# A change to a kernel

A Trainium2 kernel in Tile for eight cores. Each change is traced through the code before it is run; then its result is given, and at the end why.

## The inputs

From the reference program:

~~~python
kernel_name = 'mk_metaformer_d1_conv_nhwc128_9d13c5'
~~~

The reference program's inputs, by name, type and shape, before any split over the cores:

~~~text
x: bfloat16 [4, 256, 128, 128]
L0_conv_wq: bfloat16 [256, 256]
L0_conv_wk: bfloat16 [256, 256]
L0_conv_wv: bfloat16 [256, 256]
L0_conv_wo: bfloat16 [256, 256]
L0_conv_rq: bfloat16 [16, 16, 128, 128]
L0_conv_rk: bfloat16 [16, 16, 128, 128]
L0_conv_rv: bfloat16 [16, 16, 128, 128]
L0_conv_Gq: bfloat16 [16, 1, 1, 1]
L0_conv_Gk: bfloat16 [16, 1, 1, 1]
L0_conv_Gv1: bfloat16 [16, 1, 1, 1]
L0_conv_Gv2: bfloat16 [16, 1, 1, 1]
L0_ffn_gate_w: bfloat16 [64, 128]
L0_ffn_gate_b: bfloat16 [64]
L0_ffn_weight1: bfloat16 [64, 129, 512]
L0_ffn_weight2: bfloat16 [64, 513, 128]
~~~

## The kernel

This version passes the check below. Parts that the changes do not touch are left out, as marked.

~~~python
import concourse.bass as bass
from concourse import mybir
from concourse.masks import make_identity
dt = mybir.dt
AF = mybir.ActivationFunctionType
ALU = mybir.AluOpType
AX = mybir.AxisListType
GROUPS = [list(range(8))]
CORES = ("core_a", "core_b", "hbm")
def input_shard_spec():
    return {
        "x": (None, None, CORES, None),
        "L0_conv_rq": (None, CORES, None, None),
        "L0_conv_rk": (None, CORES, None, None),
        "L0_conv_rv": (None, CORES, None, None),
        "L0_conv_Gq": (CORES, None, None, None),
        "L0_conv_Gk": (CORES, None, None, None),
        "L0_ffn_weight1": (CORES, None, None),
        "L0_ffn_weight2": (CORES, None, None),
    }
def kernel(tc, ins, outs):
    nc = tc.nc
# ... lines 23 to 25 left out
    ACT, DVE, POOL, PE, SP = nc.scalar, nc.vector, nc.gpsimd, nc.tensor, nc.sync
    rcq = [[nc.dram_tensor(f"rcq{u}_{h}", [8, 2, 16, 1024], bf16) for h in range(2)] for u in range(8)]
    rcvv = [nc.dram_tensor(f"rcvv{u}", [8, 128, 384], bf16) for u in range(8)]
    abd = [nc.dram_tensor(f"abd{k}", [4, 8, 32, 512], bf16) for k in range(8)]
    crd = [nc.dram_tensor(f"crd{n}", [8, 128, 20], f32) for n in range(4)]
    ord_ = {J: nc.dram_tensor(f"ord{J}", [8, 8 * J, 128], f32) for J in (1, 3)}
    def coll(stream, out_ap, in_ap, rearrange=None, repeat=None, ns=15000, sizes=None):
        with tc.collective(replica_groups=GROUPS, shared_outs=[out_ap], sems=1, stream=stream) as cc:
            (recv,) = cc.sems
            inc = cc.remote_dma_broadcast_einops(out_ap, in_ap, remote_sem=recv, rearrange=rearrange, repeat=repeat, sizes=sizes)
            cc.wait_inc(recv, inc, acquire=[out_ap], expected_ns=ns)
    from contextlib import ExitStack
    top = ExitStack()
    cst = top.enter_context(tc.sbuf_pool(name="cst", bufs=1))
    ident = cst.tile([128, 128], bf16, name="ident")
    make_identity(nc, ident[:])
    ACT.preload_act_table_set("natural_log_exp_and_others")
    main = ExitStack()
    big = main.enter_context(tc.sbuf_pool(name="big", bufs=1))
    wk = main.enter_context(tc.sbuf_pool(name="wk", bufs=1))
    ps = main.enter_context(tc.psum_pool(name="ps", bufs=1))
    def WK(tag, bufs, shape, dtype):
        return wk.tile(shape, dtype, tag=tag, bufs=bufs, name=tag)
    HOT = ("nb", "mx", "rz", "rzb", "m28", "df8", "var8", "rs8", "st8")
    def SM(shape, dtype, name):
        return wk.tile(shape, dtype, tag="sm_" + name, bufs=2 if name in HOT else 1, name=name)
    def MISC(shape, dtype, name):
        return ps.tile(shape, dtype, tag="misc", bufs=2, name=name)
    def ACC(name):
        return ps.tile([128, 512], f32, tag="acc", bufs=2, name=name)
    def XT(u, eng=None):
        n, gb = u // 2, u % 2
        xt = WK("xt", 1, [128, 2, 8, 128], bf16)
        (eng or ACT).dma_start(xt[:], x[n, :, :, :].rearrange("(k p) g j -> p k g j", p=128)[:, :, 8 * gb:8 * gb + 8, :])
        return xt
    xts = {0: XT(0, SP)}
    wT = {}
    for nm in ("wq", "wk", "wv", "wo"):
        raw = WK("xr", 1, [128, 2, 256], bf16)
        SP.dma_start(raw[:], ins["L0_conv_" + nm][:, :].rearrange("(m p) c -> p m c", p=128))
        wt = cst.tile([128, 2, 256], bf16, name=nm + "T")
        for kh in range(2):
            pt = MISC([128, 2, 128], bf16, "pt")
            for m in range(2):
                PE.transpose(pt[:, m, :], raw[:, m, kh * 128:(kh + 1) * 128], ident[:])
            if nm in ("wq", "wk"):
                for m in range(2):
                    DVE.tensor_copy(wt[:, kh, :].rearrange("p (h m d c) -> p h m d c", h=2, m=2, d=4)[:, :, m, :, :],
                                    pt[:, m, :].rearrange("p (d h c) -> p h d c", d=4, h=2))
            else:
                DVE.tensor_copy(wt[:, kh, :], pt[:].rearrange("p a b -> p (a b)"))
        wT[nm] = wt
    gv1 = cst.tile([128, 16], f32, name="gv1")
    gv1b = cst.tile([128, 16], bf16, name="gv1b")
    SP.dma_start(gv1b[:], ins["L0_conv_Gv1"][:, :, :, :].rearrange("a b c d -> (a b c d)").partition_broadcast(128))
    DVE.tensor_copy(gv1[:], gv1b[:])
    vs = big.tile([128, 8, 8, 48], bf16, name="vs")
    POOL.memset(vs[:, :, :, 16:32], 0.0)
    def ln_a(st, rows, eps):
        m2 = SM([128, rows], f32, f"m2{rows}")
        df = SM([128, rows], f32, f"df{rows}")
        var = SM([128, rows], f32, f"var{rows}")
        rs = SM([128, rows], f32, f"rs{rows}")
        DVE.tensor_tensor(m2[:], st[:, :, 1], st[:, :, 4], ALU.add)
        DVE.tensor_tensor(df[:], st[:, :, 1], st[:, :, 4], ALU.subtract)
        DVE.tensor_tensor(var[:], st[:, :, 2], st[:, :, 5], ALU.add)
        DVE.tensor_tensor(df[:], df[:], df[:], ALU.mult)
        DVE.tensor_scalar(df[:], df[:], 0.25, eps, op0=ALU.mult, op1=ALU.add)
        DVE.scalar_tensor_tensor(var[:], var[:], 1.0 / 128, df[:], op0=ALU.mult, op1=ALU.add)
        ACT.activation(rs[:], var[:], AF.Ln)
        ACT.activation(rs[:], rs[:], AF.Exp, scale=-0.5)
        return m2, rs
    def ln_b(p, neg):
        m2, rs = p
        if neg:
            DVE.scalar_tensor_tensor(m2[:], m2[:], -0.5, rs[:], op0=ALU.mult, op1=ALU.mult)
        else:
            DVE.tensor_scalar(m2[:], m2[:], 0.5, None, op0=ALU.mult)
    def ln_params(st, rows, eps, neg):
        p = ln_a(st, rows, eps)
        ln_b(p, neg)
        return p
    PS = {}
    def pre_stats(u, part):
        v3 = xts[u][:].rearrange("p k g j -> p (k g) j")
        if part == 0:
            PS[u] = dict(st=SM([128, 16, 6], f32, "st16"))
        st = PS[u]["st"]
        for r in range(8 * part, 8 * part + 8):
            DVE.bn_stats(st[:, r, :], v3[:, r, :])
        if part == 1:
            PS[u]["mr"] = ln_params(st, 16, 1e-6, False)
    def pre_apply(u, part):
        v3 = xts[u][:].rearrange("p k g j -> p (k g) j")
        mean, rs = PS[u]["mr"]
        for r in range(8 * part, 8 * part + 8):
            DVE.tensor_scalar(v3[:, r, :], v3[:, r, :], mean[:, r:r + 1], rs[:, r:r + 1], op0=ALU.subtract, op1=ALU.mult)
    def pre_conv(u, idx):
        h, qk, ck = idx // 4, idx // 2 % 2, idx % 2
        xt = xts[u]
        if idx % 4 == 0:
            PS[u]["qs"] = WK("qs", 2, [128, 2, 4, 8, 32], bf16)
        qs = PS[u]["qs"]
# ... lines 129 to 136 left out
    def pre_v(u, g2):
        xt = xts[u]
        pv = MISC([128, 2, 256], f32, "pv")
        for gg in range(2):
            for kh in range(2):
                PE.matmul(pv[:, gg, :], xt[:, kh, 2 * g2 + gg, :], wT["wv"][:, kh, :], start=kh == 0, stop=kh == 1)
        for gg in range(2):
            o = vs[:, :, 2 * g2 + gg, :].rearrange("w d (h c) -> w d h c", c=16)[:, :, 0:3:2, :]
            i0 = pv[:, gg, :].rearrange("w (d h c) -> w d h c", d=8, h=2)
            i1 = gv1[:].rearrange("w (d h) -> w d h", h=2).unsqueeze(3).to_broadcast([128, 8, 2, 16])
            DVE.tensor_tensor(o, i0, i1, ALU.mult)
    def pre_send(u):
        coll("v", rcvv[u][:, :, :], vs[:].rearrange("w d g c -> w d (g c)"), rearrange="R P S F -> S R P F")
    def pre_ln(u):
        for part in range(2):
            pre_stats(u, part)
        for part in range(2):
            pre_apply(u, part)
    def pre_all(u):
        pre_ln(u)
        for i in range(8):
            pre_conv(u, i)
        for i in range(4):
            pre_v(u, i)
        pre_send(u)
    pre_all(0)
    xts[1] = XT(1, SP)
    gsc_b = cst.tile([128, 2], bf16, name="gsc_b")
    gsc = cst.tile([128, 2], f32, name="gsc")
# ... lines 166 to 170 left out
    for k in range(2):
        t1 = big.tile([128, 4, 4, 8, 32], bf16, tag=f"T1_{k}", bufs=1, name=f"T1_{k}")
        t2 = big.tile([128, 2, 2, 4, 8, 32], bf16, tag=f"T2_{k}", bufs=1, name=f"T2_{k}")
# ... lines 174 to 176 left out
    Rh = [big.tile([128, 2, 32, 128], bf16, tag=f"R{h}", bufs=1, name=f"R{h}") for h in range(2)]
# ... lines 178 to 192 left out
    gv2b = cst.tile([128, 1], bf16, name="gv2b")
    gv2 = cst.tile([128, 1], f32, name="gv2")
    ACT.dma_start(gv2b[:], ins["L0_conv_Gv2"][:, 0, 0, :].unsqueeze(1).to_broadcast([16, 8, 1]))
    DVE.tensor_copy(gv2[:], gv2b[:])
    rvT = big.tile([128, 128, 48], bf16, name="rvT")
# ... lines 198 to 215 left out
    gwT = cst.tile([128, 64], bf16, name="gwT")
    gwr = cst.tile([64, 128], bf16, name="gwr")
# ... lines 218 to 221 left out
    gbb = cst.tile([128, 1], bf16, name="gbb")
    gb_ = cst.tile([128, 1], f32, name="gb_")
# ... lines 224 to 226 left out
    pm16 = cst.tile([128, 1], f32, name="pm16")
    POOL.memset(pm16[0:64, :], 0.0)
    POOL.memset(pm16[64:128, :], 16.0)
    vts, K1s, Es, ABs, lgs = {}, {}, {}, {}, {}
    def load_v(u):
        vt = big.tile([128, 8, 8, 48], bf16, tag="vt", bufs=1, name="vt")
        SP.dma_start(vt[:].rearrange("w s g c -> w s (g c)"), rcvv[u][:, :, :].rearrange("s w f -> w s f"))
        vts[u] = vt
    def loads(k):
# ... lines 236 to 238 left out
        K1 = big.tile([128, 8, 128], bf16, tag="K1", bufs=2, name="K1")
# ... lines 240 to 256 left out
    def k1copy(k):
        K1, K1r = K1s[k]
        DVE.tensor_copy(K1[:].rearrange("p g (a b) -> p a g b", a=4), K1r[:])
    nbs = {}
    def scores(k, jgb):
        h = k % 2
        T1, T2 = Tb[k % 2]
        K1 = K1s[k][0]
        if jgb == 0:
            Es[k] = big.tile([128, 8, 2, 16, 32], bf16, tag="E", bufs=3, name="E")
            nbs[k] = SM([128, 1], f32, "nb")
        E, nb = Es[k], nbs[k]
        sc = ps.tile([128, 2, 512], f32, tag="sc", bufs=2, name="sc")
        for g in range(8):
            for rt in range(2):
                r0 = 64 * rt
                PE.matmul(
                    sc[:, rt, :].rearrange("w (a b i g) -> w a b i g", a=4, b=4, i=4)[:, :, :, :, g],
                    K1[r0:r0 + 64, g, :],
                    T1[r0:r0 + 64, :, :, g, 4 * jgb:4 * jgb + 4].rearrange("p i a b -> p a b i"),
                    start=g == 0, stop=False, skip_group_check=True,
                )
        for jp in range(2):
            for jg in range(4):
                for rt in range(2):
                    r0 = 64 * rt
                    PE.matmul(
                        sc[:, rt, :].rearrange("w (a b i) -> w a b i", a=4, b=4)[:, 2 * jp:2 * jp + 2, jg, :],
                        Rh[h][r0:r0 + 64, jp, 4 * jgb + jg, :],
                        T2[r0:r0 + 64, jp, :, :, :, 4 * jgb + jg].rearrange("p a i g -> p a (i g)"),
                        start=False, stop=jp == 1 and jg == 3, skip_group_check=True,
                    )
        if jgb == 0:
            mx = SM([128, 1], f32, "mx")
            DVE.tensor_reduce(mx[:], sc[:].rearrange("w a b -> w (a b)"), axis=AX.X, op=ALU.max)
            DVE.tensor_scalar(nb[:], mx[:], -1.0 / 16, 12.0, op0=ALU.mult, op1=ALU.add)
        ACT.activation(E[:, jgb, :, :, :].rearrange("w a b c -> w (a b c)"), sc[:].rearrange("w a b -> w (a b)"),
                       AF.Exp, bias=nb[:], scale=1.0 / 16)
    rzs = {}
    def zsum(k):
        E = Es[k]
        rz = SM([128, 2, 32], f32, "rz")
        rzb = SM([128, 2, 32], bf16, "rzb")
        for rt in range(2):
            pz = ACC("pz")
            for jgb in range(8):
                PE.matmul(pz[:], ident[:], E[:, jgb, rt, :, :].rearrange("w a b -> w (a b)"), start=jgb == 0, stop=jgb == 7)
            DVE.tensor_reduce(rz[:, rt, :], pz[:].rearrange("w (a i) -> w i a", a=16), axis=AX.X, op=ALU.add)
        DVE.reciprocal(rz[:], rz[:])
        DVE.tensor_copy(rzb[:], rz[:])
        rzs[k] = rzb
    def norm(k, rt):
        E = Es[k]
        DVE.tensor_tensor(E[:, :, rt, :, :], E[:, :, rt, :, :],
                          rzs[k][:, rt, :].unsqueeze(1).unsqueeze(1).to_broadcast([128, 8, 16, 32]), ALU.mult)
    def ab_tile(u, q):
        vt = vts[u]
        E2 = (Es[2 * u], Es[2 * u + 1])
        if q == 0:
            ABs[u] = WK("ab", 1, [128, 8, 512], bf16)
        AB = ABs[u]
        if q < 4:
            ic = q
            pa = ACC("pa")
            for h in range(2):
                for il in range(2):
                    i = 2 * ic + il
                    ev = E2[h][:, :, i // 4, :, :].rearrange("w jb (a b) ig -> w a jb b ig", a=4)
                    for g2 in range(2):
                        for t in range(4):
                            g8 = 4 * g2 + t
                            PE.matmul(
                                pa[32 * t:32 * t + 32, il * 256 + g2 * 128: il * 256 + (g2 + 1) * 128].rearrange("p (a b c) -> p a b c", a=4, b=8),
                                vt[:, i, g8, 16 * h:16 * h + 32],
                                ev[:, :, :, :, (i % 4) * 8 + g8],
                                start=h == 0 and il == 0 and g2 == 0, stop=h == 1, skip_group_check=True,
                                tile_position=(0, 32 * t),
                            )
            ABC(AB[:, 2 * ic:2 * ic + 2, 0:256], pa[:].rearrange("p (a b) -> p a b", a=2))
        else:
            jc = q - 4
            pb = ACC("pb")
            for h in range(2):
                for jl in range(8):
                    jg = 8 * jc + jl
                    for jq in range(4):
                        PE.matmul(
                            pb[32 * jq:32 * jq + 32, jl * 64:(jl + 1) * 64].rearrange("p (r i) -> p r i", r=2),
                            rvT[:, 32 * jq + jg, 16 * h:16 * h + 32],
                            E2[h][:, jg // 4, :, 4 * jq + jg % 4, :],
                            start=h == 0 and jl == 0, stop=h == 1, skip_group_check=True,
                            tile_position=(0, 32 * jq),
                        )
            ABC(AB[:, :, 256:512].rearrange("p i (j g) -> p i j g", g=8)[:, :, 8 * jc:8 * jc + 8, :],
                pb[:].rearrange("p (j i g) -> p i j g", j=8, i=8))
        if q == 7:
            coll("ab", abd[u][:, :, :, :], AB[:], rearrange="R (t c) S F -> S t R c F", ns=12000, sizes={"t": 4})
    abc_n = [0]
    def ABC(o, i):
        abc_n[0] += 1
        if abc_n[0] % 2:
            ACT.activation(o, i, AF.Copy)
        else:
            DVE.tensor_copy(o, i)
    trs = {}
    def tx(u, m, gh):
        tr = WK("tr", 2, [128, 8, 4, 128], bf16)
        coll("t", tr[:], P[u][m][:, 4 * gh:4 * gh + 4, :], repeat="R p g j -> S p R g j")
        trs[u, m, gh] = tr
    def put(u, m, gh):
        n, gb = u // 2, u % 2
        ov = out[n, m * 128:(m + 1) * 128, :, :].rearrange("p (r q) j -> p r q j", r=8)[:, :, 8 * gb + 4 * gh:8 * gb + 4 * gh + 4, :]
        SP.dma_start(ov, trs[u, m, gh][:])
    P = {}
    def ldx(u, m, eng=ACT):
        n, gb = u // 2, u % 2
        xr = WK("xr", 1, [128, 8, 128], bf16)
        eng.dma_start(xr[:], x[n, m * 128:(m + 1) * 128, 8 * gb:8 * gb + 8, :])
        P[u][("xr", m)] = xr
    def post_load(u, eng=ACT):
        n, gb = u // 2, u % 2
        if gb == 0:
            lgs[n] = big.tile([128, 2048], f32, tag="lg", bufs=1, name="lg")
        P[u] = {}
        ldx(u, 0, eng)
        ABr = WK("ab", 1, [128, 2, 4, 512], bf16)
        for k in range(2):
            eng.dma_start(ABr[:, k, :, :], abd[u][:, 4 * k:4 * k + 4, :, :].rearrange("t s c f -> (s c) t f"))
        P[u]["ab"] = ABr
    def wo(u, m, gh):
        p = P[u]
        if gh == 0:
            p[m] = WK("tb", 2, [128, 8, 128], bf16)
        xr, ABr, tb = p[("xr", m)], p["ab"], p[m]
        pw = MISC([128, 4, 128], f32, "pw")
        PE.matmul(pw[:].rearrange("p a b -> p (a b)"), ident[:], xr[:, 4 * gh:4 * gh + 4, :].rearrange("p a b -> p (a b)"),
                  start=True, stop=False)
        for k in range(2):
            PE.matmul(pw[:], wT["wo"][:, k, m * 128:(m + 1) * 128], ABr[:, k, :, gh * 128:(gh + 1) * 128], start=False, stop=False)
        for k in range(2):
            PE.matmul(
                pw[:].rearrange("p g (q j) -> p g q j", q=4), wT["wo"][:, k, m * 128:(m + 1) * 128],
                ABr[:, k, :, 256:512].rearrange("p q (j g) -> p g q j", g=8)[:, 4 * gh:4 * gh + 4, :, :],
                start=False, stop=k == 1)
        ACT.activation(tb[:, 4 * gh:4 * gh + 4, :], pw[:], AF.Copy)
        if (m, gh) == (0, 1):
            ldx(u, 1)
    def pstats(u, m):
        st = SM([128, 8, 6], f32, "st8")
        for r in range(8):
            DVE.bn_stats(st[:, r, :], P[u][m][:, r, :])
        P[u][("mr", m)] = ln_a(st, 8, 1e-5)
    def papply(u, m):
        ln_b(P[u][("mr", m)], True)
        nm, rs = P[u][("mr", m)]
        ln = WK("ln", 2, [128, 8, 128], bf16)
        for r in range(8):
            ACT.activation(ln[:, r, :], P[u][m][:, r, :], AF.Identity, scale=rs[:, r:r + 1], bias=nm[:, r:r + 1])
        P[u][("ln", m)] = ln
    def gate(u, m, gq):
        ln = P[u][("ln", m)]
        lT = WK("lT", 2, [128, 512], bf16)
        pt = MISC([128, 4, 128], bf16, "pt")
        for a in range(4):
            PE.transpose(pt[:, a, :], ln[:, 4 * gq + a, :], ident[:])
        DVE.tensor_copy(lT[:], pt[:].rearrange("p a b -> p (a b)"))
        P[u][("lT", m, gq)] = lT
    def gate2(u, m, gq):
        lg = lgs[u // 2]
        lT = P[u][("lT", m, gq)]
        pl = MISC([128, 512], f32, "pl")
        PE.matmul(pl[64 * m:64 * m + 64, :], gwT[:], lT[:], start=True, stop=True, tile_position=(0, 64 * m))
        c0 = (u % 2) * 1024 + gq * 512
        ACT.activation(lg[64 * m:64 * m + 64, c0:c0 + 512], pl[64 * m:64 * m + 64, :], AF.Identity, bias=gb_[64 * m:64 * m + 64, :])
    def cand(n):
        lg = lgs[n]
        meta = SM([128, 20], f32, "meta")
        ix = SM([128, 8], dt.uint32, "ix")
        DVE.max(meta[:, 0:8], lg[:])
        DVE.max_index(ix[:], meta[:, 0:8], lg[:])
        ng = SM([128, 1], f32, "ng")
        DVE.tensor_scalar(ng[:], meta[:, 0:1], -1.0, None, op0=ALU.mult)
        se = SM([128, 2], f32, "se")
        for z in range(2):
            junk = WK("xr", 1, [128, 1024], bf16)
            ACT.activation(junk[:], lg[:, 1024 * z:1024 * z + 1024], AF.Exp, bias=ng[:], accum_out=se[:, z:z + 1])
        DVE.tensor_tensor(meta[:, 16:17], se[:, 0:1], se[:, 1:2], ALU.add)
        lo = SM([128, 8], dt.uint32, "lo")
        hi = SM([128, 8], dt.uint32, "hi")
        DVE.tensor_scalar(lo[:], ix[:], 127, None, op0=ALU.bitwise_and)
        DVE.tensor_scalar(hi[:], ix[:], 7, None, op0=ALU.logical_shift_right)
        lof = SM([128, 8], f32, "lof")
        hif = SM([128, 8], f32, "hif")
        DVE.tensor_copy(lof[:], lo[:])
        DVE.tensor_copy(hif[:], hi[:])
        tmp = SM([128, 8], f32, "tmp")
        DVE.tensor_scalar(tmp[:], pm16[:].to_broadcast([128, 8]), 1024.0, None, op0=ALU.mult)
        DVE.tensor_tensor(tmp[:], tmp[:], hif[:], ALU.add)
        DVE.scalar_tensor_tensor(meta[:, 8:16], lof[:], 128.0, tmp[:], op0=ALU.mult, op1=ALU.add)
        DVE.memset(meta[:, 17:20], 0.0)
        coll("cand", crd[n][:, :, :], meta[:], repeat="R p f -> S R p f", ns=8000)
    io = cst.tile([128, 128], f32, name="io")
    POOL.iota(io[:], [[1, 128]], base=0, channel_multiplier=0, allow_small_or_imprecise_dtypes=True)
    toks = cst.tile([128, 4, 4], f32, name="toks")
    prob = cst.tile([128, 4, 4], f32, name="prob")
    W, F = {}, {}
    def cand_load(n):
        lm = W[n]["lm"]
        for hf in range(2):
            SP.dma_start(lm[64 * hf:64 * hf + 64, :, :], crd[n][:, :, :].rearrange("r (m e) f -> e (r m) f", m=2))
    def merge_a(n):
        lm, Lc, Tk = W[n]["lm"], W[n]["Lc"], W[n]["Tk"]
        DVE.tensor_copy(Lc[:].rearrange("p (a k) -> p a k", k=8), lm[:, :, 0:8])
        v8, pos, posf, ngm = CA(8, f32), CA(8, dt.uint32), CA(8, f32), CA(1, f32)
        DVE.max(v8, Lc[:])
        DVE.max_index(pos, v8, Lc[:])
        DVE.tensor_copy(posf, pos)
        DVE.tensor_scalar(ngm, v8[:, 0:1], -1.0, None, op0=ALU.mult)
        ew, p8 = CA(16, f32), CA(8, f32)
        ACT.activation(ew, lm[:, :, 0], AF.Exp, bias=ngm)
        ACT.activation(p8, v8, AF.Exp, bias=ngm)
        for r in range(8):
            DVE.tensor_scalar(Tk[:, 16 * r:16 * r + 16].rearrange("p (a k) -> p a k", k=8), lm[:, 2 * r:2 * r + 2, 8:16],
                              16.0 * r, None, op0=ALU.add)
        F[n] = dict(posf=posf, ew=ew, p8=p8)
    def merge_b(n):
        lm, Lc, Tk = W[n]["lm"], W[n]["Lc"], W[n]["Tk"]
        posf, ew, p8 = (F[n][x_] for x_ in ("posf", "ew", "p8"))
        t8, tot = CA(8, f32), CA(1, f32)
        for k in range(8):
            DVE.scalar_tensor_tensor(Lc[:], io[:], posf[:, k:k + 1], Tk[:], op0=ALU.is_equal, op1=ALU.mult, accum_out=t8[:, k:k + 1])
        DVE.scalar_tensor_tensor(ew, ew, 1.0, lm[:, :, 16], op0=ALU.mult, op1=ALU.mult, accum_out=tot)
        DVE.reciprocal(tot, tot)
        for hf in range(2):
            q = slice(64 * hf, 64 * hf + 64)
            DVE.tensor_copy(toks[q, n, :], t8[q, hf::2])
            DVE.tensor_scalar(prob[q, n, :], p8[q, hf::2], tot[q, :], None, op0=ALU.mult)
        gii = CA(4, dt.uint32)
        DVE.tensor_scalar(gii, toks[:, n, :], 32768.0 * n, None, op0=ALU.add)
        F[n]["gii"] = gii
    def ffn_weights():
        i1, i2 = ins["L0_ffn_weight1"], ins["L0_ffn_weight2"]
        w1 = big.tile([128, 8, 512], bf16, tag="T1_0", bufs=1, name="w1")
        w2 = big.tile([128, 8, 4, 128], bf16, tag="T2_0", bufs=1, name="w2")
        w1b = big.tile([1, 8, 640], bf16, tag="R0", bufs=1, name="w1b")
        SP.dma_start(w1[:], i1[:, 0:128, :].rearrange("e d h -> d e h"))
        for e in range(8):
            SP.dma_start(w2[:, e, :, :], i2[e, 0:512, :].rearrange("(c p) o -> p c o", p=128))
        SP.dma_start(w1b[:, :, 0:512], i1[:, 128:129, :].rearrange("e d h -> d e h"))
        SP.dma_start(w1b[:, :, 512:640], i2[:, 512:513, :].rearrange("e d o -> d e o"))
        W.update(w1=w1, w2=w2, w1b=w1b)
    ones = cst.tile([1, 4], bf16, name="ones")
    DVE.memset(ones[:], 1.0)
    onec = cst.tile([128, 1], bf16, name="onec")
    DVE.memset(onec[:], 1.0)
    pmask = cst.tile([128, 8], bf16, name="pmask")
    pid = nc.vector.partition_id()
    pm2 = cst.tile([128, 64], bf16, name="pm2")
    DVE.tensor_tensor(pm2[:], ident[:, 0:64], ident[:, 64:128], ALU.add)
    DVE.tensor_copy(pmask[:], pm2[:, bass.ds(pid * 8, 8)])
    def fbuf(n):
        if n < 2:
            return big.tile([128, 4096], bf16, tag="T1_1" if n == 0 else "T2_1", bufs=1, name=f"fb{n}")
        return big.tile([128, 8192], bf16, tag="E", bufs=3, name=f"fb{n}")
    def CA(cols, dtype, parts=128):
        e = cols if dtype == bf16 else 2 * cols
        o = W["ca"]
        W["ca"] = o + (e + 1) // 2 * 2
        v = W["c"][0:parts, o:o + e]
        return v if dtype == bf16 else v.bitcast(dtype)
    def consts():
        c = big.tile([128, 8192], bf16, tag="R1", bufs=1, name="fc")
        W.update(c=c, ca=384)
        for n in range(4):
            W[n] = dict(lm=CA(320, f32).rearrange("p (a b) -> p a b", b=20), Lc=CA(128, f32), Tk=CA(128, f32),
                        osb=CA(128, f32))
        idf = c[:, 0:256].bitcast(f32)
        make_identity(nc, idf)
        tri = c[:, 256:384]
        POOL.memset(tri, 1.0)
        POOL.affine_select(tri, tri, pattern=[[1, 128]], compare_op=ALU.is_gt, fill=0.0, base=0, channel_multiplier=-1)
        W.update(idf=idf, tri=tri)
    rows = out[:, :, :, :].rearrange("n o i j -> (n o i) j")
    def SCP(name):
        return ps.tile([128, 2, 512], f32, tag="sc", bufs=2, name=name)
    def fb_alloc(n):
        fb = fbuf(n)
        F[n].update(fb=fb, Tr=fb[:, 0:512].rearrange("p (c d) -> p c d", c=4))
    def gat(n):
        for c in range(4):
            POOL.indirect_dma_start(out=F[n]["Tr"][:, c, :], out_offset=None, in_=rows,
                                    in_offset=bass.IndirectOffsetOnAxis(ap=F[n]["gii"][:, c:c + 1], axis=0))
    def eqs(n):
        fb = F[n]["fb"]
        tp = SCP("trow")
        trow = tp[:, 0, :]
        for c in range(4):
            PE.transpose(trow[:, 128 * c:128 * c + 128], toks[:, n, c:c + 1].to_broadcast([128, 128]), W["idf"])
        eq = fb[:, 512:2560].rearrange("p (c d) -> p c d", c=4)
        for c in range(4):
            DVE.tensor_scalar(eq[:, c, :], trow[:], toks[:, n, c:c + 1], None, op0=ALU.is_equal)
        eqd = fb[:, 2560:3072].rearrange("p (c d) -> p c d", c=4)
        for c in range(4):
            DVE.tensor_tensor(eqd[:, c, :], eq[:, c, 128 * c:128 * c + 128], W["tri"], ALU.mult)
        pcnt = tp[:, 1, :]
        for d in range(4):
            for c in range(d + 1):
                PE.matmul(pcnt[:, d:d + 1], eq[:, c, 128 * d:128 * d + 128] if c < d else eqd[:, d, :], onec[:],
                          start=d == 0 and c == 0, stop=c == d, skip_group_check=True)
        si, sii = CA(4, f32), CA(4, dt.uint32)
        DVE.scalar_tensor_tensor(si, pcnt[:, 0:4], 262144.0, toks[:, n, :], op0=ALU.mult, op1=ALU.add)
        DVE.tensor_scalar(sii, si, 32768.0 * n, None, op0=ALU.add)
        F[n].update(eq=eq, sii=sii)
    def pool_rows(ns):
        J = len(ns)
        st = CA(24 * J, f32).rearrange("p (a b) -> p a b", b=6)
        for j, n in enumerate(ns):
            for c in range(4):
                DVE.bn_stats(st[:, 4 * j + c, :], F[n]["Tr"][:, c, :])
        mean, rs = ln_params(st, 4 * J, 1e-5, False)
        pp = SCP("pp")[:, 0, :]
        for j, n in enumerate(ns):
            lr = F[n]["fb"][:, 3072:3584].rearrange("p (c d) -> p c d", c=4)
            Pc = CA(32, bf16).rearrange("p (c e) -> p c e", c=4)
            for c in range(4):
                z = 4 * j + c
                DVE.tensor_scalar(lr[:, c, :], F[n]["Tr"][:, c, :], mean[:, z:z + 1], rs[:, z:z + 1], op0=ALU.subtract, op1=ALU.mult)
                DVE.tensor_scalar(Pc[:, c, :], pmask[:], prob[:, n, c:c + 1], None, op0=ALU.mult)
            for c in range(4):
                PE.matmul(pp[:, 8 * j:8 * j + 8], lr[:, c, :], Pc[:, c, :], start=j == 0 and c == 0, stop=c == 3, skip_group_check=True)
        plT = CA(8 * J, bf16).rearrange("p (e j) -> p e j", e=8)
        DVE.tensor_copy(plT, pp[:, 0:8 * J].rearrange("p (j e) -> p e j", e=8))
        F["pl", J] = plT
    def experts(ns):
        J = len(ns)
        plT = F["pl", J]
        w1, w2, w1b = W["w1"], W["w2"], W["w1b"]
        ph = SCP("ph")[:, 0, :]
        for z in range(32):
            e, c = z // 4, z % 4
            PE.matmul(ph[:, J * z:J * z + J], w1[:, e, 128 * c:128 * c + 128], plT[:, e, :], start=z == 0, stop=False, skip_group_check=True)
        for z in range(32):
            e, c = z // 4, z % 4
            PE.matmul(ph[:, J * z:J * z + J], w1b[:, e, 128 * c:128 * c + 128], ones[:, 0:J], start=False, stop=True, skip_group_check=True)
        hT = CA(32 * J, bf16)
        ACT.activation(hT, ph[:, 0:32 * J], AF.Gelu)
        po = SCP("po")
        for z in range(32):
            e, c = z // 4, z % 4
            PE.matmul(po[:, 0, J * e:J * e + J], w2[:, e, c, :], hT[:, J * z:J * z + J], start=z == 0, stop=False, skip_group_check=True)
        for e in range(8):
            PE.matmul(po[:, 0, J * e:J * e + J], w1b[:, e, 512:640], ones[:, 0:J], start=False, stop=True, skip_group_check=True)
        oT = CA(8 * J, f32)
        DVE.tensor_copy(oT.rearrange("p (j e) -> p e j", e=8), po[:, 0, 0:8 * J].rearrange("p (e j) -> p e j", e=8))
        PE.transpose(po[0:8 * J, 1, 0:128], oT, W["idf"])
        o8 = CA(128, f32, 8 * J)
        DVE.tensor_copy(o8, po[0:8 * J, 1, 0:128])
        F["o8", J] = o8
    def send_o(J):
        o8 = F["o8", J]
        coll("o", ord_[J][:, :, :], o8, repeat="R p f -> S R p f", ns=8000)
    def new_rows(n, j, J):
        fb, Tr, eq = (F[n][x_] for x_ in ("fb", "Tr", "eq"))
        osb = W[n]["osb"]
        for hf in range(2):
            SP.dma_start(osb[64 * hf:64 * hf + 64, :], ord_[J][:, 8 * j:8 * j + 8, :])
        Ws = fb[:, 2560:3072].rearrange("p (c d) -> p c d", c=4)
        for c in range(4):
            DVE.tensor_scalar(Ws[:, c, :], osb[:], prob[:, n, c:c + 1], None, op0=ALU.mult)
        pr = SCP("pr")[:, 0, :]
        for d in range(4):
            for c in range(4):
                PE.matmul(pr[:, 128 * d:128 * d + 128], eq[:, c, 128 * d:128 * d + 128], Ws[:, c, :], start=c == 0, stop=c == 3)
        orow = fb[:, 3584:4096].rearrange("p (c d) -> p c d", c=4)
        DVE.tensor_tensor(orow, pr[:].rearrange("p (c d) -> p c d", c=4), Tr, ALU.add)
        F[n]["orow"] = orow
    def scat(n):
        for d in range(4):
            POOL.indirect_dma_start(
                out=rows, out_offset=bass.IndirectOffsetOnAxis(ap=F[n]["sii"][:, d:d + 1], axis=0),
                in_=F[n]["orow"][:, d, :], in_offset=None, bounds_check=131071, oob_is_err=False)
    E_ = mybir.EngineType
    with tc.manual_schedule(engines={E_.PE, E_.Activation, E_.DVE, E_.SP, E_.Pool}):
# ... lines 640 to 644 left out
        def slot(u, s):
            k = 2 * u + s // 8
            w2, w3 = u + 2, u + 3
            if s in (0, 8) and k > 0:
                zsum(k - 1)
            if u == 0:
                if s in (4, 8):
                    rv_setup(s // 8)
            if s == 0 and u > 1:
                wo(u - 2, 0, 1)
            if s in (1, 2) and k > 0:
                norm(k - 1, s - 1)
            if s in (2, 3) and u > 1:
                wo(u - 2, 1, s - 2)
            if s in (1, 2, 3) and w2 < 8:
                for i in ((0, 1), (2, 3, 4), (5, 6, 7))[s - 1]:
                    pre_conv(w2, i)
            if 4 <= s <= 7 and u > 0:
                ab_tile(u - 1, 2 * s - 8)
                ab_tile(u - 1, 2 * s - 7)
            if u > 1:
                v_ = u - 2
                if s in (1, 4, 9, 12):
                    i = (1, 4, 9, 12).index(s)
                    tx(v_, i // 2, i % 2)
                if s in (4, 9, 12):
                    i = (4, 9, 12).index(s)
                    put(v_, i // 2, i % 2)
                if s == 3:
                    pstats(v_, 0)
                if s == 4:
                    pstats(v_, 1)
                if s == 5:
                    papply(v_, 0)
                if s == 7:
                    papply(v_, 1)
                if 9 <= s <= 12:
                    gate(v_, (s - 9) // 2, (s - 9) % 2)
                if 11 <= s <= 14:
                    gate2(v_, (s - 11) // 2, (s - 11) % 2)
                if s == 15:
                    put(v_, 1, 1)
                if s == 15 and u % 2 == 1:
                    cand((u - 3) // 2)
            if w2 < 8 and s in (9, 10):
                pre_v(w2, 2 * s - 18)
                pre_v(w2, 2 * s - 17)
                if s == 10:
                    pre_send(w2)
            if w3 < 8:
                if s == 11:
# ... lines 696 to 701 left out
            if s in (11, 12):
                norm(k - 1, s - 11)
            if s == 12 and u > 0:
                post_load(u - 1)
            if s == 15 and u > 0:
                wo(u - 1, 0, 0)
            if s == 7 and u > 0:
                load_v(u)
        for u in range(8):
            for s in range(16):
                k = 2 * u + s // 8
                if u == 7 and s == 8:
                    ffn_weights()
                scores(k, s % 8)
                slot(u, s)
                if s % 8 == 7 and k + 2 < 16:
                    loads(k + 2)
                    k1copy(k + 2)
        zsum(15)
        norm(15, 0)
        norm(15, 1)
        consts()
        cand_load(0)
        cand_load(1)
        wo(6, 0, 1)
        tx(6, 0, 0)
        wo(6, 1, 0)
        tx(6, 0, 1)
        put(6, 0, 0)
        wo(6, 1, 1)
        put(6, 0, 1)
        pstats(6, 0)
        merge_a(0)
        tx(6, 1, 0)
        cand_load(2)
        put(6, 1, 0)
        for q in range(8):
            ab_tile(7, q)
            if q == 0:
                papply(6, 0)
            if q == 1:
                merge_b(0)
            if q == 2:
                pstats(6, 1)
            if q == 3:
                merge_a(1)
            if q == 4:
                papply(6, 1)
            if q == 5:
                merge_b(1)
            if q == 6:
                merge_a(2)
        post_load(7, SP)
        tx(6, 1, 1)
        put(6, 1, 1)
        for gq in range(2):
            gate(6, 0, gq)
        merge_b(2)
        for gq in range(2):
            gate2(6, 0, gq)
        for gq in range(2):
            gate(6, 1, gq)
        for gq in range(2):
            gate2(6, 1, gq)
        for n in range(3):
            fb_alloc(n)
        for n in range(3):
            gat(n)
        eqs(0)
        wo(7, 0, 0)
        wo(7, 0, 1)
        tx(7, 0, 0)
        put(7, 0, 0)
        pstats(7, 0)
        wo(7, 1, 0)
        tx(7, 0, 1)
        put(7, 0, 1)
        papply(7, 0)
        wo(7, 1, 1)
        tx(7, 1, 0)
        put(7, 1, 0)
        pstats(7, 1)
        for gq in range(2):
            gate(7, 0, gq)
        papply(7, 1)
        for gq in range(2):
            gate2(7, 0, gq)
        for gq in range(2):
            gate(7, 1, gq)
        eqs(1)
        tx(7, 1, 1)
        for gq in range(2):
            gate2(7, 1, gq)
        cand(3)
        pool_rows((0, 1, 2))
        eqs(2)
        cand_load(3)
        put(7, 1, 1)
        experts((0, 1, 2))
        send_o(3)
        merge_a(3)
        merge_b(3)
        fb_alloc(3)
        gat(3)
        eqs(3)
        for n in range(3):
            new_rows(n, n, 3)
        scat(0)
        scat(1)
        pool_rows((3,))
        experts((3,))
        send_o(1)
        scat(2)
        new_rows(3, 0, 1)
        scat(3)
    main.close()
    top.close()
~~~

## The check

Each version is built for the chip and then run in the instruction-level simulator with its race detector on. The run must end, and the outputs must be finite and agree with the reference within bounds. A version can fail by a data race, a semaphore race, a deadlock, NaN or inf, wrong values, a read of memory that it has not written, or a refusal by the build. The simulator fills memory that was never written with NaN and refuses most reads of bytes that still belong to an earlier tile. Tile gives a tile its slot at its first write; tiles of one tag take their slots in the order in which the code first writes them, while other ready work may be reordered; a deadlock over slots is found when the kernel is built.

## Change 1, to the kernel above

~~~diff
--- before.py
+++ after.py
@@ -28,7 +28,7 @@
     rcvv = [nc.dram_tensor(f"rcvv{u}", [8, 128, 384], bf16) for u in range(8)]
     abd = [nc.dram_tensor(f"abd{k}", [4, 8, 32, 512], bf16) for k in range(8)]
     crd = [nc.dram_tensor(f"crd{n}", [8, 128, 20], f32) for n in range(4)]
-    ord_ = {J: nc.dram_tensor(f"ord{J}", [8, 8 * J, 128], f32) for J in (1, 3)}
+    ord_ = {ns: nc.dram_tensor(f"ord{ns[0]}", [8, 8 * len(ns), 128], f32) for ns in ((0, 1), (2,), (3,))}
     def coll(stream, out_ap, in_ap, rearrange=None, repeat=None, ns=15000, sizes=None):
         with tc.collective(replica_groups=GROUPS, shared_outs=[out_ap], sems=1, stream=stream) as cc:
             (recv,) = cc.sems
@@ -428,19 +428,15 @@
         PE.matmul(pl[64 * m:64 * m + 64, :], gwT[:], lT[:], start=True, stop=True, tile_position=(0, 64 * m))
         c0 = (u % 2) * 1024 + gq * 512
         ACT.activation(lg[64 * m:64 * m + 64, c0:c0 + 512], pl[64 * m:64 * m + 64, :], AF.Identity, bias=gb_[64 * m:64 * m + 64, :])
-    def cand(n):
+    C = {}
+    def cand_a(n):
         lg = lgs[n]
         meta = SM([128, 20], f32, "meta")
         ix = SM([128, 8], dt.uint32, "ix")
         DVE.max(meta[:, 0:8], lg[:])
-        DVE.max_index(ix[:], meta[:, 0:8], lg[:])
         ng = SM([128, 1], f32, "ng")
         DVE.tensor_scalar(ng[:], meta[:, 0:1], -1.0, None, op0=ALU.mult)
-        se = SM([128, 2], f32, "se")
-        for z in range(2):
-            junk = WK("xr", 1, [128, 1024], bf16)
-            ACT.activation(junk[:], lg[:, 1024 * z:1024 * z + 1024], AF.Exp, bias=ng[:], accum_out=se[:, z:z + 1])
-        DVE.tensor_tensor(meta[:, 16:17], se[:, 0:1], se[:, 1:2], ALU.add)
+        DVE.max_index(ix[:], meta[:, 0:8], lg[:])
         lo = SM([128, 8], dt.uint32, "lo")
         hi = SM([128, 8], dt.uint32, "hi")
         DVE.tensor_scalar(lo[:], ix[:], 127, None, op0=ALU.bitwise_and)
@@ -454,6 +450,17 @@
         DVE.tensor_tensor(tmp[:], tmp[:], hif[:], ALU.add)
         DVE.scalar_tensor_tensor(meta[:, 8:16], lof[:], 128.0, tmp[:], op0=ALU.mult, op1=ALU.add)
         DVE.memset(meta[:, 17:20], 0.0)
+        C[n] = dict(meta=meta, ng=ng)
+    def cand_b(n):
+        lg = lgs[n]
+        se = SM([128, 2], f32, "se")
+        for z in range(2):
+            junk = WK("xr" if n == 0 else "xt", 1, [128, 1024], bf16)
+            ACT.activation(junk[:], lg[:, 1024 * z:1024 * z + 1024], AF.Exp, bias=C[n]["ng"][:], accum_out=se[:, z:z + 1])
+        C[n]["se"] = se
+    def cand_c(n):
+        meta, se = C[n]["meta"], C[n]["se"]
+        DVE.tensor_tensor(meta[:, 16:17], se[:, 0:1], se[:, 1:2], ALU.add)
         coll("cand", crd[n][:, :, :], meta[:], repeat="R p f -> S R p f", ns=8000)
     io = cst.tile([128, 128], f32, name="io")
     POOL.iota(io[:], [[1, 128]], base=0, channel_multiplier=0, allow_small_or_imprecise_dtypes=True)
@@ -498,15 +505,13 @@
         i1, i2 = ins["L0_ffn_weight1"], ins["L0_ffn_weight2"]
         w1 = big.tile([128, 8, 512], bf16, tag="T1_0", bufs=1, name="w1")
         w2 = big.tile([128, 8, 4, 128], bf16, tag="T2_0", bufs=1, name="w2")
-        w1b = big.tile([1, 8, 640], bf16, tag="R0", bufs=1, name="w1b")
+        wb = CA(640, bf16, 8)
         SP.dma_start(w1[:], i1[:, 0:128, :].rearrange("e d h -> d e h"))
         for e in range(8):
             SP.dma_start(w2[:, e, :, :], i2[e, 0:512, :].rearrange("(c p) o -> p c o", p=128))
-        SP.dma_start(w1b[:, :, 0:512], i1[:, 128:129, :].rearrange("e d h -> d e h"))
-        SP.dma_start(w1b[:, :, 512:640], i2[:, 512:513, :].rearrange("e d o -> d e o"))
-        W.update(w1=w1, w2=w2, w1b=w1b)
-    ones = cst.tile([1, 4], bf16, name="ones")
-    DVE.memset(ones[:], 1.0)
+        SP.dma_start(wb[:, 0:512], i1[:, 128, :])
+        SP.dma_start(wb[:, 512:640], i2[:, 512, :])
+        W.update(w1=w1, w2=w2, wb=wb)
     onec = cst.tile([128, 1], bf16, name="onec")
     DVE.memset(onec[:], 1.0)
     pmask = cst.tile([128, 8], bf16, name="pmask")
@@ -514,10 +519,6 @@
     pm2 = cst.tile([128, 64], bf16, name="pm2")
     DVE.tensor_tensor(pm2[:], ident[:, 0:64], ident[:, 64:128], ALU.add)
     DVE.tensor_copy(pmask[:], pm2[:, bass.ds(pid * 8, 8)])
-    def fbuf(n):
-        if n < 2:
-            return big.tile([128, 4096], bf16, tag="T1_1" if n == 0 else "T2_1", bufs=1, name=f"fb{n}")
-        return big.tile([128, 8192], bf16, tag="E", bufs=3, name=f"fb{n}")
     def CA(cols, dtype, parts=128):
         e = cols if dtype == bf16 else 2 * cols
         o = W["ca"]
@@ -525,7 +526,7 @@
         v = W["c"][0:parts, o:o + e]
         return v if dtype == bf16 else v.bitcast(dtype)
     def consts():
-        c = big.tile([128, 8192], bf16, tag="R1", bufs=1, name="fc")
+        c = big.tile([128, 8192], bf16, tag="R0", bufs=1, name="fc")
         W.update(c=c, ca=384)
         for n in range(4):
             W[n] = dict(lm=CA(320, f32).rearrange("p (a b) -> p a b", b=20), Lc=CA(128, f32), Tk=CA(128, f32),
@@ -539,17 +540,23 @@
     rows = out[:, :, :, :].rearrange("n o i j -> (n o i) j")
     def SCP(name):
         return ps.tile([128, 2, 512], f32, tag="sc", bufs=2, name=name)
+    def PB(early, name):
+        return ACC(name) if early else SCP(name)[:, 0, :]
     def fb_alloc(n):
-        fb = fbuf(n)
+        if n == 0:
+            W["fbE"] = big.tile([128, 8192], bf16, tag="E", bufs=3, name="fbE")
+        if n < 2:
+            fb = W["fbE"][:, 4096 * n:4096 * n + 4096]
+        else:
+            fb = big.tile([128, 4096], bf16, tag="T1_1" if n == 2 else "T2_1", bufs=1, name=f"fb{n}")
         F[n].update(fb=fb, Tr=fb[:, 0:512].rearrange("p (c d) -> p c d", c=4))
     def gat(n):
         for c in range(4):
             POOL.indirect_dma_start(out=F[n]["Tr"][:, c, :], out_offset=None, in_=rows,
                                     in_offset=bass.IndirectOffsetOnAxis(ap=F[n]["gii"][:, c:c + 1], axis=0))
-    def eqs(n):
+    def eqs_a(n):
         fb = F[n]["fb"]
-        tp = SCP("trow")
-        trow = tp[:, 0, :]
+        trow = PB(n < 2, "trow")
         for c in range(4):
             PE.transpose(trow[:, 128 * c:128 * c + 128], toks[:, n, c:c + 1].to_broadcast([128, 128]), W["idf"])
         eq = fb[:, 512:2560].rearrange("p (c d) -> p c d", c=4)
@@ -558,7 +565,10 @@
         eqd = fb[:, 2560:3072].rearrange("p (c d) -> p c d", c=4)
         for c in range(4):
             DVE.tensor_tensor(eqd[:, c, :], eq[:, c, 128 * c:128 * c + 128], W["tri"], ALU.mult)
-        pcnt = tp[:, 1, :]
+        F[n].update(eq=eq, eqd=eqd)
+    def eqs_b(n):
+        eq, eqd = F[n]["eq"], F[n]["eqd"]
+        pcnt = PB(n < 2, "pcnt")
         for d in range(4):
             for c in range(d + 1):
                 PE.matmul(pcnt[:, d:d + 1], eq[:, c, 128 * d:128 * d + 128] if c < d else eqd[:, d, :], onec[:],
@@ -566,60 +576,77 @@
         si, sii = CA(4, f32), CA(4, dt.uint32)
         DVE.scalar_tensor_tensor(si, pcnt[:, 0:4], 262144.0, toks[:, n, :], op0=ALU.mult, op1=ALU.add)
         DVE.tensor_scalar(sii, si, 32768.0 * n, None, op0=ALU.add)
-        F[n].update(eq=eq, sii=sii)
-    def pool_rows(ns):
+        F[n].update(sii=sii)
+    def rows_a(ns):
         J = len(ns)
         st = CA(24 * J, f32).rearrange("p (a b) -> p a b", b=6)
         for j, n in enumerate(ns):
             for c in range(4):
                 DVE.bn_stats(st[:, 4 * j + c, :], F[n]["Tr"][:, c, :])
-        mean, rs = ln_params(st, 4 * J, 1e-5, False)
-        pp = SCP("pp")[:, 0, :]
+        F["ln", ns] = ln_a(st, 4 * J, 1e-5)
+        for n in ns:
+            Pc = CA(32, bf16).rearrange("p (c e) -> p c e", c=4)
+            for c in range(4):
+                DVE.tensor_scalar(Pc[:, c, :], pmask[:], prob[:, n, c:c + 1], None, op0=ALU.mult)
+            F[n]["Pc"] = Pc
+    def rows_b(ns):
+        ln_b(F["ln", ns], False)
+        mean, rs = F["ln", ns]
         for j, n in enumerate(ns):
             lr = F[n]["fb"][:, 3072:3584].rearrange("p (c d) -> p c d", c=4)
-            Pc = CA(32, bf16).rearrange("p (c e) -> p c e", c=4)
             for c in range(4):
                 z = 4 * j + c
                 DVE.tensor_scalar(lr[:, c, :], F[n]["Tr"][:, c, :], mean[:, z:z + 1], rs[:, z:z + 1], op0=ALU.subtract, op1=ALU.mult)
-                DVE.tensor_scalar(Pc[:, c, :], pmask[:], prob[:, n, c:c + 1], None, op0=ALU.mult)
+            F[n]["lr"] = lr
+    def rows_c(ns):
+        J = len(ns)
+        pp = SCP("pp")[:, 0, :]
+        for j, n in enumerate(ns):
             for c in range(4):
-                PE.matmul(pp[:, 8 * j:8 * j + 8], lr[:, c, :], Pc[:, c, :], start=j == 0 and c == 0, stop=c == 3, skip_group_check=True)
+                PE.matmul(pp[:, 8 * j:8 * j + 8], F[n]["lr"][:, c, :], F[n]["Pc"][:, c, :], start=j == 0 and c == 0, stop=c == 3, skip_group_check=True)
         plT = CA(8 * J, bf16).rearrange("p (e j) -> p e j", e=8)
         DVE.tensor_copy(plT, pp[:, 0:8 * J].rearrange("p (j e) -> p e j", e=8))
-        F["pl", J] = plT
-    def experts(ns):
+        F["pl", ns] = plT
+    def exp_a(ns):
         J = len(ns)
-        plT = F["pl", J]
-        w1, w2, w1b = W["w1"], W["w2"], W["w1b"]
+        plT, w1, wb = F["pl", ns], W["w1"], W["wb"]
         ph = SCP("ph")[:, 0, :]
+        for j in range(J):
+            for c in range(4):
+                PE.matmul(ph[:, 0:32 * J].rearrange("p (e c j) -> p e c j", e=8, c=4)[:, :, c, j], wb[:, 128 * c:128 * c + 128], ident[0:8, 0:8],
+                          start=j == 0 and c == 0, stop=False, skip_group_check=True)
         for z in range(32):
             e, c = z // 4, z % 4
-            PE.matmul(ph[:, J * z:J * z + J], w1[:, e, 128 * c:128 * c + 128], plT[:, e, :], start=z == 0, stop=False, skip_group_check=True)
+            PE.matmul(ph[:, J * z:J * z + J], w1[:, e, 128 * c:128 * c + 128], plT[:, e, :], start=False, stop=True, skip_group_check=True)
+        hT = CA(32 * J, bf16)
+        ACT.activation(hT, ph[:, 0:32 * J], AF.Gelu)
+        F["h", ns] = hT
+    def exp_b(ns):
+        J = len(ns)
+        hT, w2, wb = F["h", ns], W["w2"], W["wb"]
+        po = SCP("po")
+        for j in range(J):
+            PE.matmul(po[:, 0, 0:8 * J].rearrange("p (j e) -> p j e", j=J)[:, j, :], wb[:, 512:640], ident[0:8, 0:8],
+                      start=j == 0, stop=False, skip_group_check=True)
         for z in range(32):
             e, c = z // 4, z % 4
-            PE.matmul(ph[:, J * z:J * z + J], w1b[:, e, 128 * c:128 * c + 128], ones[:, 0:J], start=False, stop=True, skip_group_check=True)
-        hT = CA(32 * J, bf16)
-        ACT.activation(hT, ph[:, 0:32 * J], AF.Gelu)
-        po = SCP("po")
-        for z in range(32):
-            e, c = z // 4, z % 4
-            PE.matmul(po[:, 0, J * e:J * e + J], w2[:, e, c, :], hT[:, J * z:J * z + J], start=z == 0, stop=False, skip_group_check=True)
-        for e in range(8):
-            PE.matmul(po[:, 0, J * e:J * e + J], w1b[:, e, 512:640], ones[:, 0:J], start=False, stop=True, skip_group_check=True)
+            PE.matmul(po[:, 0, 0:8 * J].rearrange("p (j e) -> p j e", j=J)[:, :, e], w2[:, e, c, :], hT[:, J * z:J * z + J],
+                      start=False, stop=c == 3, skip_group_check=True)
         oT = CA(8 * J, f32)
-        DVE.tensor_copy(oT.rearrange("p (j e) -> p e j", e=8), po[:, 0, 0:8 * J].rearrange("p (e j) -> p e j", e=8))
+        DVE.tensor_copy(oT, po[:, 0, 0:8 * J])
+        F["o", ns] = (po, oT)
+    def exp_c(ns):
+        J = len(ns)
+        po, oT = F["o", ns]
         PE.transpose(po[0:8 * J, 1, 0:128], oT, W["idf"])
-        o8 = CA(128, f32, 8 * J)
+        o8 = F[ns[0]]["fb"][0:8 * J, 3584:3840].bitcast(f32)
         DVE.tensor_copy(o8, po[0:8 * J, 1, 0:128])
-        F["o8", J] = o8
-    def send_o(J):
-        o8 = F["o8", J]
-        coll("o", ord_[J][:, :, :], o8, repeat="R p f -> S R p f", ns=8000)
-    def new_rows(n, j, J):
+        coll("o", ord_[ns][:, :, :], o8, repeat="R p f -> S R p f", ns=8000)
+    def new_rows(n, j, ns):
         fb, Tr, eq = (F[n][x_] for x_ in ("fb", "Tr", "eq"))
         osb = W[n]["osb"]
         for hf in range(2):
-            SP.dma_start(osb[64 * hf:64 * hf + 64, :], ord_[J][:, 8 * j:8 * j + 8, :])
+            SP.dma_start(osb[64 * hf:64 * hf + 64, :], ord_[ns][:, 8 * j:8 * j + 8, :])
         Ws = fb[:, 2560:3072].rearrange("p (c d) -> p c d", c=4)
         for c in range(4):
             DVE.tensor_scalar(Ws[:, c, :], osb[:], prob[:, n, c:c + 1], None, op0=ALU.mult)
@@ -685,7 +712,11 @@
                 if s == 15:
                     put(v_, 1, 1)
                 if s == 15 and u % 2 == 1:
-                    cand((u - 3) // 2)
+                    cand_a((u - 3) // 2)
+                if u in (4, 6) and s == 0:
+                    cand_b((u - 4) // 2)
+                if u in (4, 6) and s == 2:
+                    cand_c((u - 4) // 2)
             if w2 < 8 and s in (9, 10):
                 pre_v(w2, 2 * s - 18)
                 pre_v(w2, 2 * s - 17)
@@ -707,10 +738,33 @@
                 wo(u - 1, 0, 0)
             if s == 7 and u > 0:
                 load_v(u)
+            if u == 7:
+                if s == 9:
+                    merge_a(0)
+                if s == 10:
+                    merge_b(0)
+                if s == 11:
+                    merge_a(1)
+                if s == 12:
+                    merge_b(1)
+                    for n in range(2):
+                        fb_alloc(n)
+                        gat(n)
+                if s == 13:
+                    eqs_a(0)
+                if s == 14:
+                    eqs_a(1)
+                    eqs_b(0)
+                if s == 15:
+                    eqs_b(1)
+                    rows_a((0, 1))
         for u in range(8):
             for s in range(16):
                 k = 2 * u + s // 8
                 if u == 7 and s == 8:
+                    consts()
+                    cand_load(0)
+                    cand_load(1)
                     ffn_weights()
                 scores(k, s % 8)
                 slot(u, s)
@@ -720,54 +774,53 @@
         zsum(15)
         norm(15, 0)
         norm(15, 1)
-        consts()
-        cand_load(0)
-        cand_load(1)
         wo(6, 0, 1)
+        cand_b(2)
+        cand_c(2)
         tx(6, 0, 0)
         wo(6, 1, 0)
         tx(6, 0, 1)
+        wo(6, 1, 1)
+        rows_b((0, 1))
+        cand_load(2)
         put(6, 0, 0)
-        wo(6, 1, 1)
         put(6, 0, 1)
-        pstats(6, 0)
-        merge_a(0)
-        tx(6, 1, 0)
-        cand_load(2)
-        put(6, 1, 0)
         for q in range(8):
             ab_tile(7, q)
             if q == 0:
+                pstats(6, 0)
+                rows_c((0, 1))
+            if q == 1:
                 papply(6, 0)
-            if q == 1:
-                merge_b(0)
             if q == 2:
+                exp_a((0, 1))
                 pstats(6, 1)
             if q == 3:
-                merge_a(1)
+                papply(6, 1)
             if q == 4:
-                papply(6, 1)
+                exp_b((0, 1))
             if q == 5:
-                merge_b(1)
-            if q == 6:
-                merge_a(2)
+                exp_c((0, 1))
         post_load(7, SP)
-        tx(6, 1, 1)
-        put(6, 1, 1)
+        merge_a(2)
         for gq in range(2):
             gate(6, 0, gq)
         merge_b(2)
+        fb_alloc(2)
+        gat(2)
         for gq in range(2):
             gate2(6, 0, gq)
+        tx(6, 1, 0)
+        put(6, 1, 0)
+        tx(6, 1, 1)
+        put(6, 1, 1)
         for gq in range(2):
             gate(6, 1, gq)
         for gq in range(2):
             gate2(6, 1, gq)
-        for n in range(3):
-            fb_alloc(n)
-        for n in range(3):
-            gat(n)
-        eqs(0)
+        new_rows(0, 0, (0, 1))
+        scat(0)
+        eqs_a(2)
         wo(7, 0, 0)
         wo(7, 0, 1)
         tx(7, 0, 0)
@@ -778,6 +831,7 @@
         put(7, 0, 1)
         papply(7, 0)
         wo(7, 1, 1)
+        eqs_b(2)
         tx(7, 1, 0)
         put(7, 1, 0)
         pstats(7, 1)
@@ -786,33 +840,39 @@
         papply(7, 1)
         for gq in range(2):
             gate2(7, 0, gq)
+        tx(7, 1, 1)
         for gq in range(2):
             gate(7, 1, gq)
-        eqs(1)
-        tx(7, 1, 1)
         for gq in range(2):
             gate2(7, 1, gq)
-        cand(3)
-        pool_rows((0, 1, 2))
-        eqs(2)
+        cand_a(3)
+        cand_b(3)
+        rows_a((2,))
+        cand_c(3)
+        rows_b((2,))
         cand_load(3)
         put(7, 1, 1)
-        experts((0, 1, 2))
-        send_o(3)
+        new_rows(1, 1, (0, 1))
+        rows_c((2,))
+        exp_a((2,))
+        exp_b((2,))
         merge_a(3)
         merge_b(3)
         fb_alloc(3)
         gat(3)
-        eqs(3)
-        for n in range(3):
-            new_rows(n, n, 3)
-        scat(0)
+        exp_c((2,))
+        eqs_a(3)
         scat(1)
-        pool_rows((3,))
-        experts((3,))
-        send_o(1)
+        eqs_b(3)
+        rows_a((3,))
+        rows_b((3,))
+        rows_c((3,))
+        exp_a((3,))
+        new_rows(2, 0, (2,))
+        exp_b((3,))
+        exp_c((3,))
         scat(2)
-        new_rows(3, 0, 1)
+        new_rows(3, 0, (3,))
         scat(3)
     main.close()
     top.close()
~~~

### Trace

1. The diff, hunk by hunk.
- `ord_` is keyed by tuples: (0,1), (2,), (3,), with `8*len(ns)` rows each.
- `cand` becomes `cand_a` (DVE), `cand_b` (two ACT Exp passes into `junk`, tag `xr` for n=0 and `xt` otherwise) and `cand_c` (sum and broadcast).
- `ffn_weights` takes bias `wb` from `CA` on 8 partitions; `ones` and `fbuf` go.
- `consts` takes tag `R0` instead of `R1`.
- `fb_alloc` puts n=0,1 in one `E` tile, n=2 in `T1_1`, n=3 in `T2_1`.
- `eqs`, `pool_rows` and `experts` are split; `PB` uses ACC banks for n<2; expert biases enter through `ident[0:8,0:8]`; `o8` moves into `fb`.
- `slot` calls `cand_a` at s=15 of odd u, `cand_b` at u=4,6 s=0, `cand_c` at s=2; u=7 gains merges, gathers and `eqs`. The tail is reordered.

2. `ord_` and `o8`. For (0,1), J=2, `o8` is `fb[0:16, 3584:3840]`, or 128 f32 columns, against `[8,16,128]`. `new_rows(0, 0, (0, 1))` and `new_rows(1, 1, (0, 1))` read rows 0:8 and 8:16 of each sender. The shapes agree. `orow` later covers those columns; its write stands after the send in the code, and Tile orders it after the send's read of `o8`.

3. `consts` early. At u=7 s=8, k=15 and `h = k % 2` is 1, so `scores` reads `Rh[1]`; `R0` was last read at k=14. `T1_0` and `T2_0` are also last read at k=14. `consts()` precedes `ffn_weights()`, so `W["ca"]` exists when `wb` is cut. Size of `c` in bf16 columns: 384 + 4x1408 = 6016; `wb` 640 gives 6656; merges 4x124 give 7152; `si`/`sii` 64, statistics 192, `Pc` 128, `plT` 32, `hT` 128, `oT` 64 give 7760, under 8192. This closes.

4. `fbE` in tag `E`, bufs=3. At u=7 s=12 the live tiles are `Es[14]` and `Es[15]`; the third slot is that of `Es[13]`, read last by `ab_tile(6, ...)` at s=4..7. It is free. `T1_1` and `T2_1` are needed only after `scores(15, 7)`. This closes.

5. Expert matmuls. `wb[:, 128c:128c+128]` (K=8) against `ident[0:8,0:8]` yields the bias of expert e in column e. The first of these in the bank carries start; per the Trainium skill's PSUM page the later ones find their bits clear and overwrite, then the weight matmuls add. `[:, :, c, j]` addresses column J(4e+c)+j, the same as `J*z+j`. `po` in (j e) order agrees with the direct `oT` copy. No fault.

6. `cand_b(0)`, tag `xr`, bufs=1. Does another `xr` tile live there? In `slot(4, 0)` the order is `zsum(7)`, then `wo(2, 0, 1)`, and later `cand_b(0)`. The end of `wo` has `if (m, gh) == (0, 1): ldx(u, 1)`, which allocates xr(2,1) and loads it by an ACT DMA. The first `junk` therefore takes the slot after xr(2,1).

7. Readers of xr(2,1): `wo(u - 2, 1, s - 2)` for s in (2, 3), which is `wo(2, 1, 0)` at u=4 s=2 and `wo(2, 1, 1)` at s=3, each a PE matmul on `xr[:, 4 * gh:4 * gh + 4, :]`. `junk` can be written only after both.

8. Can PE reach `wo(2, 1, 1)` while ACT stands at `junk`? The engines are listed in `tc.manual_schedule`, taken as keeping each engine in code order. ACT order: exp(8,0) from `scores(8, 0)`, the copy of `wo(2,0,1)`, the xr(2,1) DMA, junk z=0, junk z=1, then exp(8,1). Tag `sc` has two slots:
- `scores(8, 1)` takes the slot of (7,7), whose exp precedes `slot(3, 15)`: free.
- `scores(8, 2)` takes the slot of (8,0), whose exp is ahead of junk: free.
- `scores(8, 3)` takes the slot of (8,1), whose exp stands behind junk on ACT: not free.
In the loop `scores(k, s % 8)` comes before `slot(u, s)`, so PE meets `scores(8, 3)` before `wo(2, 1, 1)`.

9. The cycle: junk z=0 waits for release of xr(2,1), hence for `wo(2, 1, 1)`; that stands behind `scores(8, 3)` on PE; that waits for exp(8,1); exp(8,1) stands behind junk z=0 on ACT. ACT is in-order on the chip too (strict FIFO in the Trainium skill's TensorE page).

10. Does this argument wrongly condemn the old code, whose junk also used `xr`? There junk came at u=3 s=15, with xr(2,0) live and its last reader `wo(2, 0, 1)` at u=4 s=0. PE had to pass `wo(2,0,0)`, `scores(8, 0)` and `zsum(7)`. `scores(8, 0)` needed the slot of (7,6), with its exp done, and `zsum(7)` needed exp(7,7), ahead of junk. Two MISC slots served the two `pw` tiles and two ACC slots the `pz` tiles. PE reached the last reader, so no cycle formed. The move turns a one-step wait into a three-step wait, beyond the two `sc` slots.

11. `cand_b(1)` at u=6 uses `xt`; the last `xts[7]` reader is `pre_v(7, 3)` at u=5 s=10, so that one is free. `cand_b(2)` in the tail also takes `xt`. `lgs[0]` at u=4 s=0 is safe from its successor, whose first write is `gate2` at u=4 s=11. The kept `meta` and `ng` tiles have one buffer each, with no next `cand_a` before `cand_c`.

12. `ln` tiles of `rows_a((0, 1))`: the `m28`/`rs8` tags have two buffers, and `rows_b` reads them before `pstats(6, 0)` is written in code order. No fault.

13. Weighing. The left-out parts of `pre_conv` and `slot` can only add work; they do not remove the four edges of step 9. The one assumption is code order under the manual schedule. The cycle lies at u=4, independent of timing, and the rest of the change shows no earlier fault. The forecast is a deadlock over the `xr` slot, found when the kernel is built.

Verdict before the run: it deadlocks (chance of passing: 4 in 100).

### Result

The version deadlocked.

~~~text
concourse.bass_interp.DeadlockException: Deadlock detected!
Tile xr_5355 (needed by I-5356, InstActivation from kernel.py::459) is waiting for a slot of tag 'xr' (without tag= or offset=, a tile's tag is its name) of pool 'wk' (bufs=1); all of that tag's slots are held by xr_5352.
Tile pw_5444 (needed by I-5445, InstMatmult from kernel.py::392) is waiting for a slot of tag 'misc' of pool 'ps' (bufs=2); all of that tag's slots are held by pq_5395, pq_5399.
Tile vt_6140 (needed by I-6141, InstDMACopy from kernel.py::233) is waiting for a slot of tag 'vt' (without tag= or offset=, a tile's tag is its name) of pool 'big' (bufs=1); all of that tag's slots are held by vt_4771.
If the tiles on a line above must be live at the same time, raise bufs= for their tag or give some of them another tag.
Core 0, ins I-5358, InstActivation from kernel.py::459 deadlocked waiting for instruction I-5356, InstActivation from kernel.py::459 to start in instruction I-5358
Core 0, ins I-5392, InstActivation from kernel.py::293 deadlocked waiting for instruction I-5358, InstActivation from kernel.py::459 to start in instruction I-5392
Core 0, ins I-5398, InstActivation from kernel.py::134 deadlocked waiting for instruction I-5392, InstActivation from kernel.py::293 to start in instruction I-5398
Core 0, ins I-5402, InstActivation from kernel.py::134 deadlocked waiting for instruction I-5398, InstActivation from kernel.py::134 to start in instruction I-5402
Core 0, ins I-5441, InstActivation from kernel.py::293 deadlocked waiting for instruction I-5402, InstActivation from kernel.py::134 to start in instruction I-5441
Core 0, ins I-5446, InstMatmult from kernel.py::395 deadlocked waiting for instruction I-5445, InstMatmult from kernel.py::392 to start in instruction I-5446
Core 0, ins I-5447, InstMatmult from kernel.py::395 deadlocked waiting for instruction I-5446, InstMatmult from kernel.py::395 to start in instruction I-5447
[cut]
~~~

## Trying a fix

Steps 6 to 9 found this fault: `xr_5355`, wanted by I-5356 (line 459), is junk z=0 and `xr_5352` is xr(2,1). I-5392 (line 293) is an exp behind it. Tag `ln` has two slots, free from `gate(1, 1, 1)` to `papply(2, 0)`; `xt` holds `xts[6]`.

~~~diff
--- before.py
+++ after.py
@@ -456,5 +456,5 @@
         se = SM([128, 2], f32, "se")
         for z in range(2):
-            junk = WK("xr" if n == 0 else "xt", 1, [128, 1024], bf16)
+            junk = WK("ln", 2, [128, 1024], bf16)
             ACT.activation(junk[:], lg[:, 1024 * z:1024 * z + 1024], AF.Exp, bias=C[n]["ng"][:], accum_out=se[:, z:z + 1])
         C[n]["se"] = se
~~~

At each `cand_b` the readers of both `ln` slots, the transposes of `gate`, stand earlier in the code, and later `papply` writes follow junk on ACT. Each junk fills the same 1024 bf16 columns as an `ln` tile, so no space is added. The early merges, gathers and split experts never ran; recounted slots, columns and reads show no second cycle, but a hidden fault there is the main risk. Chance of passing: 82 in 100.

The patched version passed the check.

The run bears out the cause and that no second fault was hidden; the patched version was not run on a chip. The patch cures the fault and keeps `cand_b` where the change put it. It gives up no overlap that the printed code shows. By the same argument, moving `cand_b(0)` behind `wo(2, 1, 1)`, with `cand_c(0)` after it, should also do; that version was not run. "`xt` holds `xts[6]`" rests partly on left-out lines, where that tile is likely loaded.

## Why change 1 failed

The deciding rule comes from the message and the code: a `bufs=1` tag gives its slot to a new tile only once the old one's readers are done, and manual scheduling keeps each engine in code order. Before the change, junk stood at u=3 s=15, where the held tile's last reader was `wo(2, 0, 1)`, needing nothing from ACT behind junk.

On a chip. The build stops while the instructions are being ordered, so no program exists and nothing reaches a chip.

The trace in hindsight. The forecast before the first run was right. Steps 6, 7 and 9 decided it, and they hold.

Step 8 picked the `sc` slot at `scores(8, 3)` as PE's block; that edge holds, but the message shows PE stopped earlier, at `wo(2, 1, 0)` over `misc`. The two tiles there likely come from `pre_conv(6, 0)` and `pre_conv(6, 1)`. Their evacuation sits in left-out lines, so that edge could not be fully read.

The assumption of steps 8 and 13, code order under the manual schedule, is borne out by the chain of ACT waits. The steps on `fbE`, the expert matmuls and the rest fit the patched version, which keeps every line of the change except the one that gives junk its tag and `bufs`. It no longer puts junk in `xt`, so its run does not test what step 11 says of that tag.

To carry over. When a scratch tile is moved in a manually ordered kernel and its tag has `bufs=1`, find the tile whose slot it must take, and that tile's last use, and check that the engine of that use can reach it without any slot or result that the waiting engine supplies later.
